# A change to a kernel

A Trainium2 kernel in raw Bass. Each change is traced through the code before it is run; then its result is given, and at the end why.

## The inputs

From the reference program:

~~~python
kernel_name = 'mk_perceiver_d1_seqx_r4_82c844'
~~~

The reference program's inputs, by name, type and shape:

~~~text
x: float32 [1, 256, 512]
ctx_2048: float32 [1, 4096, 512]
L0_xattn_Wq: float32 [512, 512]
L0_xattn_bq: float32 [512]
L0_xattn_Wkv: float32 [512, 1024]
L0_xattn_bkv: float32 [1024]
L0_xattn_Wp: float32 [512, 512]
L0_xattn_bp: float32 [512]
L0_attn_W_D_Q: float32 [512, 384]
L0_attn_W_U_Q: float32 [384, 2048]
L0_attn_W_Q_R: float32 [384, 1024]
L0_attn_W_D_KV: float32 [512, 128]
L0_attn_W_U_K: float32 [128, 2048]
L0_attn_W_K_R: float32 [512, 1024]
L0_attn_W_U_V: float32 [128, 2048]
L0_attn_W_O: float32 [2048, 512]
L0_ffn_w_gate: float32 [2048, 512]
L0_ffn_w_up: float32 [2048, 512]
L0_ffn_w_down: float32 [512, 2048]
~~~

## The kernel

This version passes the check below. Parts that the changes do not touch are left out, as marked.

~~~python
from contextlib import ExitStack
import math
import numpy as np
import concourse.bass as bass
from concourse import mybir
F32 = mybir.dt.float32
BF16 = mybir.dt.bfloat16
F16 = mybir.dt.float16
I32 = mybir.dt.int32
ALU = mybir.AluOpType
ACT = mybir.ActivationFunctionType
AX = mybir.AxisListType.X
P = 128
D = 512
N = 256
QT = N // P
M = 4096
KC = D // P
H, HD = 16, 32
G = 4
HG = H // G
TOK = 512
STEPS = M // TOK
SLOTS = 2 * HG
UNITS = H * QT
SCW = 1024
NCH = M // SCW
MAGIC = 12582912.0
EPS = 1e-5
F16_TOP = 16384.0
K_DVE = 3
# ... lines 32 to 34 left out
NH, DH, DR = 16, 128, 64
DCQ, DCV = 384, 128
QC = DCQ // P
I = 2048
IB = I // P
def build(nc, x, ctxT, wkv, bkvT, wq, bq, wp, bp, wdq, wuq, wqr, wdkv, wuk, wkr, wuv, wo,
          wg, wu, wd, ident, identb, rotate, cosT, sinT, had, out):
    with ExitStack() as es:
        sk_dram = nc.dram_tensor("key_scales", [G, P, P], F32).ap()
        ARENA = 208896 // 4
        arena = es.enter_context(nc.sbuf_tensor("arena", [P, ARENA], F32))
        top = [0]
        def at(off, shape, dt=F32):
            n = int(np.prod(shape)) * (2 if dt in (BF16, F16) else 4)
            ap = arena[:, off // 4:(off + n) // 4]
            if dt != F32:
                ap = ap.bitcast(dt)
            if len(shape) == 2:
                ap = ap.rearrange("p (a b) -> p a b", a=shape[0])
            elif len(shape) == 3:
                ap = ap.rearrange("p (a b c) -> p a b c", a=shape[0], b=shape[1])
            return ap
        def place(nbytes):
            off = top[0]
            top[0] += (nbytes + 31) // 32 * 32
            assert top[0] <= ARENA * 4, top[0]
            return off
        o_ctx = place(4 * KC * M)
        o_v32 = place(4 * M)
        o_skb = place(3 * 4 * M // 2)
# ... lines 65 to 69 left out
        o_wkv = place(4 * 2 * KC * P)
        o_k32 = place(2 * 4 * TOK)
        o_kb = place(2 * 2 * TOK)
        o_vb = place(2 * 2 * SCW)
        o_qt = place(2 * G * N)
        o_oall = place(4 * QT * D)
        EXTENTS = 2 + STEPS + 2 * (G - 1)
# ... lines 77 to 79 left out
        ctx16 = [at(o_ctx, [KC, M], F16), at(o_ctx + 2 * KC * M, [KC, M], F16)]
        stage = [at(o, [KC, TOK]) for o in (o_skb, o_skb + 8192, o_skb + 16384, o_p, o_pt)]
        wstage = [at(o_vb, [KC, P]), at(o_vb + 4 * D, [KC, P])]
        v32 = at(o_v32, [M])
        skb = at(o_skb, [3, M // 2])
# ... lines 85 to 89 left out
        w16 = [[at(o_wkv + 1024 * (2 * v + part), [KC, P], F16) for part in range(2)] for v in range(2)]
        k32 = at(o_k32, [2, TOK])
        kb = at(o_kb, [2, TOK], BF16)
        vb = at(o_vb, [2, SCW], BF16)
        qT = at(o_qt, [G, N], BF16)
        o_all = at(o_oall, [QT, D])
        wq_sb = at(o_sc, [KC, D])
        x_sb = at(o_sc + 8192, [QT, D])
        xn = at(o_sc + 12288, [QT, D])
        xnT = at(o_sc + 16384, [KC, N])
        q32 = at(o_sc + 20480, [QT, D])
        bq_sb = at(o_sc + 24576, [D])
        qb = at(o_sc + 26624, [QT, D], BF16)
        id32 = small([P])
        idb = small([P], BF16)
        bkv_sb = small([2 * G])
        stats = small([QT, 6])
        mv = small([QT, 2])
# ... lines 108 to 120 left out
        sv = small([G])
        vinv = small([G])
        smax = small([2, NCH])
        mfin = small([2])
        ebias = small([2])
        rsum = small([UNITS, 2])
        rtot = small([UNITS])
        rinv = small([UNITS])
        ps = es.enter_context(nc.psum_tensor("ps", [P, 8, 512], F32))
# ... lines 130 to 137 left out
        ld_x, ld_wq, ld_const, ld_bq = sem("ld_x"), sem("ld_wq"), sem("ld_const"), sem("ld_bq")
# ... lines 139 to 146 left out
        kproj, kevac, kx, kxu, kbr, kbt, kbe = (sem(n) for n in (
            "k_projected", "k_evacuated", "k_turned", "k_scaled", "k_rounded", "k_back", "k_stored"))
        vscale, vunit, kunit = sem("v_scales"), sem("v_units"), sem("k_units")
        vproj, vevac, vabs, vint, vtr, vst = (sem(n) for n in (
            "v_projected", "v_evacuated", "v_absmax", "v_rounded", "v_turned", "v_stored"))
        skt, sktE = sem("sk_turned"), sem("sk_evacuated")
        scs, scu, mf, eb, ex, pr = (sem(n) for n in (
# ... lines 154 to 158 left out
        mla = {}
        for name, shape in (("dq", [KC, DCQ]), ("dkv", [KC, DCV]), ("kr", [KC, NH * DR]), ("qr", [QC, NH * DR]),
                            ("uk", [NH * DH]), ("uq", [QC, NH * DH]), ("uv", [NH * DH])):
            mla[name] = at(off, shape)
            off += 4 * int(np.prod(shape))
        assert off <= o_skb
        WCH = 2048
        wg32 = at(o_ctx + 8192, [KC, I])
        wu32 = at(o_ctx + 8192 + 32768, [KC, I])
        wgb = [at(o_ctx + o, [I], BF16) for o in (0, 4096, 8192, 12288)]
# ... lines 169 to 177 stand in the diff
        qccT = at(o_skb + 26624, [4, N])
        cos_sb = at(o_skb + 30720, [N])
        sin_sb = at(o_skb + 31744, [N])
        wo_sb = at(o_skb, [NH, D])
        tt = [at(o_skb, [QT, I]), at(o_skb + 16384, [QT, I])]
        rest = o_skb + 32768
        e2 = at(rest, [2, QT, N])
        pT2 = at(rest + 4096, [2, QT, N])
        rtmp = at(rest + 8192, [2, N])
        rot_sb = at(rest + 10240, [P])
        ones = at(rest + 10752, [P])
        had_sb = at(rest + 11264, [P])
        xi = at(rest + 11776, [QT, D], BF16)
        xiT = at(rest + 13824, [KC, N], BF16)
        sil = at(rest + 15872, [4, D])
        junk = at(rest + 15872, [WCH])
        uT = at(rest + 19968, [2, 4, P])
        tiT = at(rest, [IB, N], BF16)
        xn3 = pT2.rearrange("p a b c -> p (a b c)").rearrange("p (a b) -> p a b", a=QT)
        assert rest + 24064 <= o_p and o_ctx + 73728 + 8192 <= o_skb
        qbT = at(o_p, [NH, N])
        v2 = at(o_p + 16384, [QT, NH * DH])
        kbT = at(o_p + 32768, [NH, N])
        qrT = at(o_p + 49152, [NH // 2, N])
        krT = at(o_p + 57344, [NH // 2, N])
        assert o_p + 65536 <= o_oall
        oT2 = qbT
        y_sb = at(o_p, [QT, I])
        ti = at(o_p + 16384, [QT, I], BF16)
        x1 = o_all
        nmax2 = small([2, QT])
        sum2 = small([2, QT])
        wsum = small([12])
        wmean = small([3])
        winv = small([3])
# ... lines 213 to 219 stand in the diff
        ld_wo, ld_g, ld_u = sem("ld_wo"), sem("ld_gate"), sem("ld_up")
        ld_d = [sem(f"ld_down{k}") for k in range(4)]
        oxt, oxe, wpp, oxp, x1s = (sem(n) for n in ("ox_turned", "ox_stored", "wp_scaled", "ox_projected", "x1_done"))
        pj, pja, pjd, rp, rpu = (sem(n) for n in ("job_done", "job_by_act", "job_by_dve", "rotated", "rope_done"))
        sc2, nb2, ex2, pn2, pt2, pe2, av2, as2, wo2 = (sem(n) for n in (
            "scores2", "bias2", "exp2", "p2_scaled", "p2_turned", "p2_stored", "av2", "av2_stored", "wo2_done"))
        ones_s, wgs, wum, gq = sem("ones_set"), sem("w_summed"), sem("w_mean"), sem("gate_up_rounded")
        xis, xit, xie, gp, ga, gd = (sem(n) for n in (
            "xi_done", "xi_turned", "xi_stored", "gate_up_psum", "silu_done", "gated"))
        wdclip, wdsc, wdr, wdch, tern = sem("down_clipped"), sem("down_scale"), sem("down_rounded"), sem("pool_chain"), sem("ternary_steps")
# ... lines 230 to 238 left out
        def butterflies(eng, t, cols, mark, done):
            for stage in range(4):
                src, dst = tt[stage % 2], tt[(stage + 1) % 2]
                a, b = (m[:, t, :].rearrange("p (n two m w) -> p n two m w", two=2, m=1 << stage, w=P)
                        for m in (src, dst))
                eng.tensor_tensor(b[:, :, 0, :, cols], a[:, :, 0, :, cols], a[:, :, 1, :, cols],
                                  ALU.add).then_inc(mark, 1)
# ... lines 246 to 249 left out
        def pairs(dst, w, src, kc, blocks):
            return [(dst[:, b:b + 2, :], [(lambda k, m=m: w(k, m), src, kc) for m in (b, b + 1)])
                    for b in range(0, blocks, 2)]
        def jobs():
# ... lines 254 to 257 left out
            out = [(qccT[:, 0:2, :], [(lambda k, m=m: mla["dq"][:, k, m * P:(m + 1) * P], x_of, KC) for m in (0, 1)]),
                   (qccT[:, 2:4, :], [(lambda k: mla["dq"][:, k, 2 * P:3 * P], x_of, KC),
                                      (lambda k: mla["dkv"][:, k, :], x_of, KC)])]
            out += pairs(krT, col("kr"), x_of, KC, NH // 2)
            out += pairs(qrT, col("qr"), q_of, QC, NH // 2)
            out += pairs(kbT, lambda k, m: mla["uk"][:, m * P:(m + 1) * P], c_of, 1, NH)
            out += pairs(qbT, col("uq"), q_of, QC, NH)
# ... lines 265 to 270 left out
        JOBS = jobs()
        NJ = len(JOBS)
        KR0, QR0, UK0, UQ0, V0 = 2, 6, 10, 18, 26
        NROPE = NH // 2
        need_w = {0: ["dq"], 1: ["dkv"], KR0: ["kr"], QR0: ["qr"], UK0: ["uk"], UQ0: ["uq"], V0: ["uv"]}
        block = es.enter_context(nc.Block())
        SLOT_END = UNITS + 3
        V_LAG = 3
        PRE = STEPS + V_LAG
        def tasks(s):
            g = (s + SLOTS) // SLOTS
            i = (s + SLOTS) % SLOTS
            return [(g, 2 * i), (g, 2 * i + 1)] if g < G else []
# ... lines 284 to 294 left out
        def weights_due(s):
            g, i = (s + SLOTS) // SLOTS, (s + SLOTS) % SLOTS
            if i == SLOTS // 2 - 2 and 1 <= g < G:
                return weights_extent(g, 1)
            if i == SLOTS - 2 and g + 1 < G:
# ... lines 300 to 302 left out
        def _(sp):
            sp.dma_start(x_sb, x.rearrange("(t p) d -> p t d", p=P)).then_inc(ld_x, 16)
            sp.dma_start(id32[:, :], ident).then_inc(ld_const, 16)
            sp.dma_start(idb[:, :], identb).then_inc(ld_const, 16)
            sp.dma_start(bkv_sb[:, :], bkvT).then_inc(ld_const, 16)
            for v in range(2):
                sp.dma_start(wstage[v], wkv[:, 0, v]).then_inc(ld_wkv[v], 16)
            for j in range(STEPS):
                if j == 1:
                    sp.dma_start(wq_sb, wq).then_inc(ld_wq, 16)
                    sp.dma_start(bq_sb, bq.partition_broadcast(P)).then_inc(ld_bq, 16)
                if j >= len(stage):
                    sp.wait_ge(xlo, ctx_extent(j - len(stage)) + 1)
                    sp.wait_ge(xlp, j - len(stage) + 1)
                sp.dma_start(stage[j % len(stage)],
                             ctxT.rearrange("(k p) t -> p k t", p=P)[:, :, j * TOK:(j + 1) * TOK]
                             ).then_inc(ld_ctx[j], 16)
            for g in range(G):
                if g + 1 < G:
                    sp.wait_ge(kproj, STEPS * (g + 1))
                    if g:
                        sp.wait_ge(vtr, NCH * g)
                    sp.dma_start(wstage[0], wkv[:, g + 1, 0]).then_inc(ld_wkv[0], 16)
                sp.wait_ge(sktE, g + 1)
                sp.dma_start(sk_dram[g], skT[:, :]).then_inc(st_sk, 16)
                sp.wait_ge(st_sk, 16 * (g + 1))
                for hh in range(HG):
                    for half in range(2):
                        n = skb_half(HG * g + hh, half)
                        if n == 0:
                            sp.wait_ge(xlo, ctx_extent(STEPS))
                            sp.wait_ge(xlp, STEPS)
                        if n >= 3:
                            h3, f3 = (n - 3) // 2, (n - 3) % 2
                            sp.wait_ge(scu, NCH * (2 * h3 + 1) + 2 * f3 + 2)
                        src = sk_dram[g].rearrange("(h t) p -> h (t p)", h=HG)[
                            hh:hh + 1, half * (M // 2):(half + 1) * (M // 2)]
                        sp.dma_start(skb[:, n % 3], src.partition_broadcast(P)).then_inc(ld_skb[n % 3], 16)
                    if hh == 1 and g + 1 < G:
                        sp.wait_ge(vproj, STEPS * (g + 1))
# ... lines 343 to 351 stand in the diff
            sp.wait_ge(rpu, NROPE)
            sp.dma_start(wo_sb, wo).then_inc(ld_wo, 16)
            sp.dma_start(wu32, wu).then_inc(ld_u, 16)
            for k in range(4):
                sp.wait_ge(tern, 3 * (KC if k < 3 else KC + 2))
                sp.dma_start(wd32[k], wd[:, k]).then_inc(ld_d[k], 16)
            for t in range(QT):
                sp.wait_ge(fin, t + 1)
                sp.dma_start(out.rearrange("(t p) d -> t p d", p=P)[t], x1[:, t, :]).then_inc(st_out, 16)
            sp.wait_ge(st_out, 16 * QT)
# ... lines 362 to 367 left out
        def p_bank(u, q):
            return 5 if u >= UNITS - SLOTS and q % 2 else 4
        @block.tensor
        def _(pe):
            pe.wait_ge(ld_const, 48)
# ... lines 373 to 376 left out
            def turn_latents():
                for t in range(QT):
                    pe.wait_ge(s_xn, t + 1)
                    for k in range(KC):
                        last = pe.transpose(ps[:, t, k * P:(k + 1) * P], xn[:, t, k * P:(k + 1) * P], id32[:, :])
                    last.then_inc(s_xnT, 1)
            def project_queries(t):
                pe.wait_ge(ld_wq, 16)
                pe.wait_ge(s_xnTe, QT)
                for k in range(KC):
                    last = pe.matmul(ps[:, t, :], xnT[:, k, t * P:(t + 1) * P], wq_sb[:, k, :],
                                     start=(k == 0), stop=(k == KC - 1))
                last.then_inc(s_q, 1)
            def turn_queries():
                pe.wait_ge(s_qb, QT)
                pe.wait_ge(xs, ctx_extent(STEPS))
                for t in range(QT):
                    for g in range(G):
                        last = pe.transpose(ps[:, 2, :].bitcast(BF16)[:, (t * G + g) * P:(t * G + g + 1) * P],
                                            qb[:, t, g * P:(g + 1) * P], idb[:, :])
                last.then_inc(s_qT, 1)
            def project(g, t, ks):
# ... lines 399 to 409 left out
                for k in ks:
                    for i, (wpart, cpart) in enumerate(((0, 0), (0, 1), (1, 0))):
                        last = pe.matmul(ps[:, bank, :], w16[v][wpart][:, k, :], ctx16[cpart][:, k, tok],
                                         start=(k == 0 and i == 0), stop=(k == KC - 1 and i == 2))
                if ks[-1] == KC - 1:
                    last.then_inc(vproj if v else kproj, 1)
                    read[bank] = (vevac if v else kevac, g * STEPS + j + 1)
            def spread_max(e):
                if e is None:
                    return
                pe.wait_ge(xm, e + 1)
                if e < 2 + STEPS:
                    if e:
                        pe.wait_ge(xs, e)
                    dst = ps[:, 2, 0:P]
                else:
                    free(6)
                    dst = ps[:, 6, 0:P]
                    read[6] = (xs, e + 1)
                pe.matmul(dst, xmax[:, e:e + 1].broadcast_to([P, P]), id32[:, :], start=True,
# ... lines 430 to 444 left out
            def turn_back(g, j):
# ... lines 446 to 453 left out
                last.then_inc(kbt, 1)
# ... lines 455 to 461 left out
            def scores(u, c):
                h, t = u // QT, u % QT
                g, r = h // HG, 32 * (h % HG)
                n = u * NCH + c
                if u == 0 and c == 0:
                    pe.wait_ge(s_qTe, 1)
                if n >= 2:
                    pe.wait_ge(scu, n - 1)
                elif n == 1:
# ... lines 471 to 478 left out
            def turn_p(u, q):
                if q % 2 == 0:
                    pe.wait_ge(pr, 2 * u + q // 2 + 1)
# ... lines 482 to 488 left out
            def values(u):
# ... lines 490 to 494 left out
                pe.wait_ge(vst, NCH * (g + 1))
# ... lines 496 to 500 left out
            def turn_values(g, c):
                free(6)
                pe.wait_ge(vint, NCH * g + c + 1)
# ... lines 504 to 506 left out
                last.then_inc(vtr, 1)
                read[6] = (vst, NCH * g + c + 1)
# ... lines 509 to 514 left out
            for i in range(PRE):
                spread_ctx(i + 1)
                turn_keys(0, i - 1)
                if i < STEPS:
                    project(0, i, range(KC))
                turn_back(0, i - 2)
                if i >= V_LAG:
                    project(0, STEPS + i - V_LAG, range(KC))
# ... lines 523 to 526 left out
            for s in range(SLOT_END):
                todo = tasks(s)
                now = 0 <= s < UNITS
                late = 0 <= s - 2 < UNITS
# ... lines 531 to 537 left out
                if 0 <= s - 3 < UNITS:
# ... lines 539 to 553 left out
                if first is not None:
# ... lines 555 to 564 left out
                if first is not None:
# ... lines 566 to 574 left out
            for t in range(QT):
                pe.wait_ge(pvu, UNITS)
                for g in range(G):
                    last = pe.transpose(ps[:, t, g * P:(g + 1) * P], o_all[:, t, g * P:(g + 1) * P], id32[:, :])
                last.then_inc(oxt, 1)
            pe.wait_ge(wpp, G)
            for t in range(QT):
                pe.wait_ge(oxe, t + 1)
                for g in range(G):
                    last = pe.matmul(ps[:, 2 + t, :], oTx[:, g, t * P:(t + 1) * P], wp_sb[:, g, :],
                                     start=(g == 0), stop=(g == G - 1))
                last.then_inc(oxp, 1)
            for t in range(QT):
                pe.wait_ge(s_xn, QT + t + 1)
                for k in range(KC):
                    last = pe.transpose(ps[:, 4 + t, k * P:(k + 1) * P], xn2[:, t, k * P:(k + 1) * P], id32[:, :])
                last.then_inc(s_xnT, 1)
            pe.wait_ge(s_xnTe, 2 * QT)
            pe.wait_ge(ld_rope, 48)
            for n, (dst, products) in enumerate(JOBS):
# ... lines 595 to 608 left out
                if r is not None:
# ... lines 610 to 612 left out
                    for b in range(2):
                        last = pe.matmul(ps[:, 6 + r % 2, b * N:(b + 1) * N], rot_sb, rope_raw(r)[:, b, :],
# ... lines 615 to 618 left out
            def scores2(h):
# ... lines 620 to 624 left out
                for t in range(QT):
                    o = ps[:, h % 2, t * N:(t + 1) * N]
# ... lines 627 to 630 left out
            def turn2(h):
# ... lines 632 to 634 left out
                for kt in range(QT):
                    for t in range(QT):
                        last = pe.transpose(ps[:, 2 + h % 2, kt * N + t * P:kt * N + (t + 1) * P],
                                            e2[:, h % 2, t, kt * P:(kt + 1) * P], id32[:, :])
                last.then_inc(pt2, 1)
            def values2(h):
                pe.wait_ge(pe2, h + 1)
                if h >= 2:
                    pe.wait_ge(as2, h - 1)
                for kt in range(QT):
                    last = pe.matmul(ps[:, 4 + h % 2, 0:N], v2[:, kt, h * DH:(h + 1) * DH], pT2[:, h % 2, kt, :],
                                     start=(kt == 0), stop=(kt == QT - 1))
                if h in MEAN_AT:
# ... lines 648 to 654 stand in the diff
                if h == 0:
                    pe.wait_ge(ld_wo, 16)
                for t in range(QT):
                    pe.matmul(ps[:, 6 + t, :], oT2[:, h, t * P:(t + 1) * P], wo_sb[:, h, :],
                              start=(h == 0), stop=(h == NH - 1)).then_inc(wo2, 1)
            for i in range(NH + 3):
                if i < NH:
                    scores2(i)
                if 0 <= i - 1 < NH:
                    turn2(i - 1)
                if 0 <= i - 2 < NH:
                    values2(i - 2)
                if 0 <= i - 3 < NH:
                    project2(i - 3)
            pe.wait_ge(ld_const, 64)
            for t in range(QT):
                pe.wait_ge(xis, t + 1)
                for k in range(KC):
# ... lines 673 to 677 left out
            for n in range(QT * 4):
# ... lines 679 to 681 left out
                for b, w in ((0, wgb), (1, wub)):
                    for k in range(KC):
                        last = pe.matmul(ps[:, 4 * b + n % 4, :], xiT[:, k, t * P:(t + 1) * P],
                                         w[k][:, c * 512:(c + 1) * 512], start=(k == 0), stop=(k == KC - 1))
                last.then_inc(gp, 1)
            def hadamard(n):
# ... lines 688 to 690 left out
                for b in range(4):
                    last = pe.matmul(ps[:, 6 + n % 2, b * P:(b + 1) * P], uT[:, n % 2, b, :], had_sb,
                                     start=True, stop=True)
                last.then_inc(hp, 1)
            def down(t):
# ... lines 696 to 698 left out
                for b in range(IB):
                    last = pe.matmul(ps[:, 2 + t, :], tiT[:, b, t * P:(t + 1) * P],
                                     wdb[b // 4][:, (b % 4) * D:(b % 4 + 1) * D], start=(b == 0), stop=(b == IB - 1))
# ... lines 702 to 724 left out
                hadamard(4 * t + 3)
            for t in range(QT):
                turn_ti(t)
                down(t)
        @block.vector
        def _(dve):
            linked = [0]
            def link(ins):
                linked[0] += 1
                ins.then_inc(chain, 1)
# ... lines 735 to 744 stand in the diff
                for t in range(QT):
                    dve.tensor_scalar(dst[:, t, :], src[:, t, :], mv[:, t, 0:1], rstd[:, t:t + 1],
                                      ALU.subtract, ALU.mult).then_inc(s_xn, 1)
            def round_queries():
                dve.wait_ge(ld_bq, 16)
                for t in range(QT):
                    hs = slice(t * H, (t + 1) * H)
                    dve.wait_ge(s_q, t + 1)
                    link(dve.tensor_tensor(q32[:, t, :], ps[:, t, :], bq_sb, ALU.add))
                    link(dve.tensor_scalar(q32[:, t, :], q32[:, t, :], HD ** -0.5, None, ALU.mult))
                    heads = q32[:, t, :].rearrange("p (h d) -> p h d", h=H)
                    link(dve.tensor_reduce(qmax[:, hs], heads, AX, ALU.max, apply_absolute_value=True))
                    link(dve.tensor_scalar(sq[:, hs], qmax[:, hs], 1.0 / 127.0, 1e-8, ALU.mult, ALU.max))
                    link(dve.reciprocal(qinv[:, hs], sq[:, hs]))
                    link(dve.tensor_scalar(nsq[:, hs], sq[:, hs], -1.0, None, ALU.mult))
                    link(dve.tensor_tensor(heads, heads, qinv[:, hs].unsqueeze(2).broadcast_to([P, H, HD]),
# ... lines 761 to 766 left out
            def key_max(g, j):
# ... lines 768 to 773 left out
                dve.tensor_reduce(scale_place(j), turned_keys(n), AX, ALU.max,
# ... lines 775 to 793 left out
            def max_values(g, j):
# ... lines 795 to 797 left out
                dve.tensor_reduce(vmax[:, j:j + 1], v32[:, j * TOK:(j + 1) * TOK], AX, ALU.max,
                                  apply_absolute_value=True).then_inc(vabs, 1)
                if j == STEPS - 1:
                    dve.wait_ge(vabs, STEPS * (g + 1))
                    link(dve.tensor_reduce(sv[:, g:g + 1], vmax[:, :], AX, ALU.max))
                    link(dve.tensor_scalar(sv[:, g:g + 1], sv[:, g:g + 1], 1.0 / 127.0, 1e-8, ALU.mult, ALU.max))
                    dve.reciprocal(vinv[:, g:g + 1], sv[:, g:g + 1]).then_inc(vscale, 1)
            def scale_scores(u, c):
                h, n = u // QT, u * NCH + c
# ... lines 807 to 809 left out
                if c == 0 and u >= 2:
                    dve.wait_ge(pr, 2 * (u - 1))
# ... lines 812 to 814 left out
                dve.tensor_tensor_reduce(
# ... lines 816 to 818 left out
                    smax[:, u % 2, c:c + 1]).then_inc(scu, 1)
            def score_max(u):
                dve.wait_ge(scu, (u + 1) * NCH)
                dve.tensor_reduce(mfin[:, u % 2:u % 2 + 1], smax[:, u % 2, :], AX, ALU.max).then_inc(mf, 1)
            def exp_bias(u):
# ... lines 824 to 827 left out
                dve.tensor_scalar(ebias[:, u % 2:u % 2 + 1], mfin[:, u % 2:u % 2 + 1], nsq[:, i:i + 1], LN255,
                                  ALU.mult, ALU.add).then_inc(eb, 1)
            def exp_sum(u):
                dve.tensor_tensor(rtot[:, u:u + 1], rsum[:, u, 0:1], rsum[:, u, 1:2], ALU.add).then_inc(rt, 1)
# ... lines 832 to 834 left out
            def round_p(u, half):
# ... lines 836 to 839 left out
                round_to(p_int[:, part], sc[:, u % 2, part], pr)
# ... lines 841 to 853 left out
            def absmax(e):
                if 2 <= e < 2 + STEPS:
                    dve.wait_ge(ld_ctx[e - 2], 16)
                elif e < 2:
# ... lines 858 to 860 left out
                dve.tensor_reduce(xmax[:, e:e + 1], extent(e)[0].rearrange("p a b -> p (a b)"), AX, ALU.max,
                                  apply_absolute_value=True).then_inc(xm, 1)
            def split_scale(e):
                src = ps[:, 2 if e < 2 + STEPS else 6, 0:P]
                dve.wait_ge(xr_, e + 1)
                link(dve.tensor_reduce(xunit[:, e:e + 1], src, AX, ALU.max))
                link(dve.tensor_scalar(xunit[:, e:e + 1], xunit[:, e:e + 1], TINY, 1.0 / F16_TOP, ALU.max, ALU.mult))
                ins = dve.reciprocal(xscale[:, e:e + 1], xunit[:, e:e + 1])
                if 2 <= e < 2 + STEPS:
                    ins = dve.tensor_scalar(unscale[:, 0:2, e - 2], xunit[:, 0:2], xunit[:, e:e + 1], None, ALU.mult)
                elif e >= 2:
                    row = (e - STEPS) % 4
                    ins = dve.tensor_scalar(unscale[:, row, :], xunit[:, 2:2 + STEPS], xunit[:, e:e + 1], None, ALU.mult)
                ins.then_inc(xs, 1)
            def low_part(e):
                src, (high, low) = extent(e)
                ks = slice(0, K_DVE if 2 <= e < 2 + STEPS else KC)
                dve.wait_ge(xhi, e + 1)
                dve.scalar_tensor_tensor(low[:, ks], src[:, ks], xscale[:, e:e + 1], high[:, ks], ALU.mult,
# ... lines 880 to 889 left out
            layernorm(x_sb, xn, 0)
# ... lines 891 to 906 left out
            for s in range(SLOT_END):
                todo = tasks(s)
                now = 0 <= s < UNITS
                late = 0 <= s - 2 < UNITS
# ... lines 911 to 914 left out
                if 0 <= s - 3 < UNITS:
# ... lines 916 to 923 left out
                if weights_due(s - 1) is not None:
# ... lines 925 to 936 left out
                if weights_due(s) is not None:
                    absmax(weights_due(s))
                key_units(g, t0)
                if 0 <= s - 1 < UNITS:
                    round_p(s - 1, 0)
                    round_p(s - 1, 1)
                    exp_sum(s - 1)
                    out_scale(s - 1)
                max_values(g, t0 - STEPS)
                if t0 == 2 * STEPS - 2:
                    max_values(g, STEPS - 1)
            dve.wait_ge(ld_wp, 32)
            dve.wait_ge(ld_xr, 16)
            for g in range(G):
# ... lines 951 to 960 stand in the diff
                dve.wait_ge(rp, r + 1)
                link(dve.tensor_tensor(rtmp, ps[:, 6 + r % 2, :].rearrange("p (a b) -> p a b", a=2),
                                       sin_sb.unsqueeze(1).broadcast_to([P, 2, N]), ALU.mult))
                link(dve.tensor_tensor(raw, raw, cos_sb.unsqueeze(1).broadcast_to([P, 2, N]), ALU.mult))
                link(dve.tensor_tensor(raw, raw, rtmp, ALU.add))
                dve.sem_inc(rpu, 1)
            for n in range(NJ):
                dst, products = JOBS[n]
                if n % 2:
                    dve.wait_ge(pj, n + 1)
                    if len(products) == 2:
                        dve.tensor_copy(dst, ps[:, n % 6, :].rearrange("p (a b) -> p a b", a=2)).then_inc(pjd, 1)
                    else:
                        dve.tensor_copy(dst, ps[:, n % 6, :]).then_inc(pjd, 1)
                if n == UQ0 - 1:
                    dve.wait_ge(ld_rope, 48)
                if rope_after(n) is not None:
                    rope(rope_after(n))
            def ternary(i):
                c, step = i // 3, i % 3
                a, k = c // KC, c % KC
                w = (wg32, wu32)[a][:, k, :]
                if i:
                    dve.wait_ge(tern, i)
                if i % 12 == 0:
                    dve.wait_ge(wgs, 4 * (a + 1))
                if step == 0:
                    dve.tensor_scalar(w, w, winv[:, a:a + 1], MAGIC, ALU.mult, ALU.add).then_inc(tern, 1)
                elif step == 1:
                    dve.tensor_scalar(w, w, MAGIC + 1.0, MAGIC - 1.0, ALU.min, ALU.max).then_inc(tern, 1)
                else:
                    dve.tensor_scalar((wgb, wub)[a][k], w, -MAGIC, None, ALU.add).then_inc(tern, 1)
# ... lines 993 to 998 stand in the diff
                    dve.wait_ge(ex2, h + 1)
                    link(dve.reciprocal(sum2[:, h % 2, :], sum2[:, h % 2, :]))
                    for t in range(QT):
                        ins = dve.tensor_scalar(e2[:, h % 2, t, :], e2[:, h % 2, t, :], sum2[:, h % 2, t:t + 1],
                                                None, ALU.mult)
                    ins.then_inc(pn2, 1)
                if i < NH:
                    dve.wait_ge(sc2, i + 1)
                    if i >= 2:
                        dve.wait_ge(ex2, i - 1)
                    link(dve.tensor_reduce(nmax2[:, i % 2, :], ps[:, i % 2, :].rearrange("p (t k) -> p t k", t=QT),
# ... lines 1010 to 1033 stand in the diff
            def to_units(src, t):
# ... lines 1035 to 1045 stand in the diff
            link(ins)
            scales_of(slice(0, QT))
            for t in range(QT):
                ins = to_units(xn3[:, t, :], t)
            link(ins)
            for t in range(QT):
                clip(xi[:, t, :], xn3[:, t, :]).then_inc(xis, 1)
            for a in range(2):
# ... lines 1054 to 1059 stand in the diff
                dve.scalar_tensor_tensor(tt[0][:, t, c * 512:(c + 1) * 512], ps[:, 4 + n % 4, :],
                                         deq[:, 1, t:t + 1], sil[:, n % 4, :], ALU.mult, ALU.mult).then_inc(gd, 1)
            for t in range(QT):
                for c in range(4):
                    gated(4 * t + c)
                dve.wait_ge(gd, 4 * t + 4)
                butterflies(dve, t, slice(0, BF), bfd, fw)
            for t in range(QT):
                dve.wait_ge(ye, 4 * t + 4)
                link(dve.tensor_reduce(amax[:, t:t + 1], y_sb[:, t, :], AX, ALU.max, apply_absolute_value=True))
                scales_of(slice(t, t + 1))
                link(to_units(y_sb[:, t, :], t))
# ... lines 1072 to 1074 left out
                link(dve.tensor_scalar(deq[:, 2, t:t + 1], amax[:, t:t + 1], wmean[:, 2:3], None, ALU.mult))
            for t in range(QT):
                dve.wait_ge(dn, t + 1)
                dve.scalar_tensor_tensor(x1[:, t, :], ps[:, 2 + t, :], deq[:, 2, t:t + 1], x1[:, t, :],
                                         ALU.mult, ALU.add).then_inc(fin, 1)
        @block.gpsimd
        def _(pool):
            def low_part(j):
                e = ctx_extent(j)
                src, high, low = (m[:, K_DVE:] for m in (extent(e)[0], *extent(e)[1]))
                pool.wait_ge(xhi, e + 1)
                pool.tensor_scalar(src, src, xscale[:, e:e + 1], 0.0, ALU.mult, ALU.add).then_inc(xlu, 1)
                pool.wait_ge(xlu, j + 1)
                pool.tensor_tensor(low, src, high, ALU.subtract).then_inc(xlp, 1)
            def split_weights(e):
                if e is None:
                    return
                src, (high, low) = extent(e)
                n = e - STEPS - 2
                pool.wait_ge(xs, e + 1)
                pool.tensor_scalar(high, src, xscale[:, e:e + 1], 0.0, ALU.mult, ALU.add).then_inc(xwh, 1)
                pool.wait_ge(xwh, 2 * n + 1)
                pool.tensor_scalar(src, src, xscale[:, e:e + 1], 0.0, ALU.mult, ALU.add).then_inc(xwh, 1)
                pool.wait_ge(xwh, 2 * n + 2)
                pool.tensor_tensor(low, src, high, ALU.subtract).then_inc(xwl, 1)
            def round_keys(g, j):
# ... lines 1101 to 1105 left out
                pool.tensor_scalar(k, k, 1.0, MAGIC, ALU.mult, ALU.add).then_inc(kunit, 1)
                pool.wait_ge(kunit, n + 1)
                if n >= 2:
                    pool.wait_ge(kbt, n - 1)
                pool.tensor_scalar(kb[:, n % 2, :], k, 1.0, -MAGIC, ALU.mult, ALU.add).then_inc(kbr, 1)
            def round_values(g, c):
                n = NCH * g + c
                v = v32[:, c * SCW:(c + 1) * SCW]
                pool.wait_ge(vscale, g + 1)
                pool.tensor_scalar(v, v, vinv[:, g:g + 1], MAGIC, ALU.mult, ALU.add).then_inc(vunit, 1)
                pool.wait_ge(vunit, n + 1)
                if c == 0 and g + 1 < G:
                    pool.wait_ge(xwl, weights_extent(g + 1, 0) - STEPS - 1)
                if n >= 2:
                    pool.wait_ge(vtr, n - 1)
                pool.tensor_scalar(vb[:, c % 2, :], v, 1.0, -MAGIC, ALU.mult, ALU.add).then_inc(vint, 1)
# ... lines 1122 to 1126 left out
            for s in range(SLOT_END):
                split_weights(weights_due(s - 1))
                todo = tasks(s)
                if 0 <= s < UNITS and s % SLOTS == 0:
# ... lines 1131 to 1135 left out
                if 0 <= s < UNITS and s % SLOTS == 0:
                    round_values(s // SLOTS, 3)
            pool.wait_ge(wdsc, 1)
            for k in range(5):
                if k < 4:
                    pool.tensor_scalar(wd32[k], wd32[k], winv[:, 2:3], MAGIC, ALU.mult, ALU.add).then_inc(wdch, 1)
                if k:
                    pool.wait_ge(wdclip, k)
                    pool.wait_ge(tern, 3 * (KC + (3 if k < 3 else 4)))
                    pool.tensor_scalar(wdb[k - 1], wd32[k - 1], 1.0, -MAGIC, ALU.mult, ALU.add).then_inc(wdr, 1)
# ... lines 1146 to 1149 left out
        def _(act):
# ... lines 1151 to 1153 left out
            def store_latents():
                for t in range(QT):
                    act.wait_ge(s_xnT, t + 1)
                    act.activation(xnT[:, :, t * P:(t + 1) * P], ps[:, t, :].rearrange("p (k a) -> p k a", k=KC),
                                   ACT.Copy).then_inc(s_xnTe, 1)
            def store_queries():
                act.wait_ge(s_qT, 1)
                act.activation(qT.rearrange("p g (t a) -> p g t a", t=QT),
                               ps[:, 2, :].bitcast(BF16).rearrange("p (t g a) -> p g t a", t=QT, g=G),
                               ACT.Copy).then_inc(s_qTe, 1)
            def store_projection(g, t):
# ... lines 1165 to 1173 left out
                else:
                    act.wait_ge(vproj, n + 1)
                    if g and j == 0:
                        act.wait_ge(vint, NCH * g)
                    act.activation(v32[:, j * TOK:(j + 1) * TOK], ps[:, bank, :], ACT.Identity,
                                   scale=unscale[:, 2 * (g % 2) + 1, j:j + 1],
                                   bias=bkv_sb[:, G + g:G + g + 1]).then_inc(vevac, 1)
            def store_keys(g, t):
                if 2 <= t <= STEPS + 1:
                    act.wait_ge(kbt, g * STEPS + t - 1)
                    if g >= 2 and t == 2:
                        act.wait_ge(scs, NCH * SLOTS * (g - 1))
# ... lines 1186 to 1204 left out
            def store_values(g, c):
                act.wait_ge(vtr, NCH * g + c + 1)
# ... lines 1207 to 1210 left out
            def high_part(e):
                src, (high, low) = extent(e)
                act.wait_ge(xs, e + 1)
                act.activation(high, src, ACT.Copy, scale=xscale[:, e:e + 1]).then_inc(xhi, 1)
# ... lines 1215 to 1232 left out
            for s in range(SLOT_END):
                todo = tasks(s)
                now = 0 <= s < UNITS
                late = 0 <= s - 2 < UNITS
                if 0 <= s - 1 < UNITS:
# ... lines 1238 to 1244 left out
                    store_values(s // SLOTS, 2 * (s % SLOTS))
                if todo:
                    store_keys(*todo[0])
                if late:
                    store_pT(s - 2, 2)
                if now and s % SLOTS < 2:
                    store_values(s // SLOTS, 2 * (s % SLOTS) + 1)
                if late:
                    store_pT(s - 2, 3)
                if todo:
# ... lines 1255 to 1269 stand in the diff
                               ACT.Copy).then_inc(oxe, 1)
            std(1)
            for t in range(QT):
                act.wait_ge(s_xnT, QT + t + 1)
                act.activation(xnT2[:, :, t * P:(t + 1) * P], ps[:, 4 + t, :].rearrange("p (k a) -> p k a", k=KC),
                               ACT.Copy).then_inc(s_xnTe, 1)
            def abs_sum(w, column):
                if column:
                    act.wait_ge(wgs, column)
                act.activation(junk, w, ACT.Abs, accum_out=wsum[:, column:column + 1]).then_inc(wgs, 1)
            for n in range(0, NJ, 2):
                dst, products = JOBS[n]
                act.wait_ge(pj, n + 1)
                if len(products) == 2:
                    act.activation(dst, ps[:, n % 6, :].rearrange("p (a b) -> p a b", a=2), ACT.Copy).then_inc(pja, 1)
                else:
                    act.activation(dst, ps[:, n % 6, :], ACT.Copy).then_inc(pja, 1)
                if n in (V0 - 2, V0):
                    act.wait_ge(ld_g, 16)
                    abs_sum(wg32[:, (n - V0 + 2) // 2, :], (n - V0 + 2) // 2)
            for i in range(NH + 1):
                if i < NH:
# ... lines 1292 to 1294 left out
                    for t in range(QT):
                        ins = act.activation(e2[:, i % 2, t, :], ps[:, i % 2, t * N:(t + 1) * N], ACT.Exp,
                                             bias=nmax2[:, i % 2, t:t + 1], scale=DH ** -0.5,
                                             accum_out=sum2[:, i % 2, t:t + 1])
                    ins.then_inc(ex2, 1)
                h = i - 1
                if h >= 0:
                    act.wait_ge(pt2, h + 1)
                    if h >= 2:
                        act.wait_ge(av2, h - 1)
                    act.activation(pT2[:, h % 2, :, :], ps[:, 2 + h % 2, :].rearrange("p (a b) -> p a b", a=QT),
# ... lines 1306 to 1317 stand in the diff
                act.activation(xiT[:, :, t * P:(t + 1) * P],
                               ps[:, 4 + t, :].bitcast(BF16)[:, 0:D].rearrange("p (k a) -> p k a", k=KC),
                               ACT.Copy).then_inc(xie, 1)
            act.wait_ge(wum, 1)
            for n in range(QT * 4):
                act.wait_ge(gp, n + 1)
                if n >= 4:
                    act.wait_ge(gd, n - 3)
                act.activation(sil[:, n % 4, :], ps[:, n % 4, :], ACT.Silu,
                               scale=deq[:, 0, n // 4:n // 4 + 1]).then_inc(ga, 1)
            def store_y(n):
# ... lines 1329 to 1346 left out
def constants():
    f = np.float32
    inv = (1.0 / f(10000.0) ** (np.arange(0, DR, 2, dtype=f) / f(DR))).astype(f)
    ang = np.arange(N, dtype=f)[:, None] * inv[None, :]
    cos = np.concatenate([np.cos(ang)] * 4, -1).astype(f).T
    sin = np.concatenate([np.sin(ang)] * 4, -1).astype(f).T
    rotate = np.zeros((P, P), f)
    for m in range(P):
        if m % DR < DR // 2:
            rotate[m + DR // 2, m] = -1.0
        else:
            rotate[m - DR // 2, m] = 1.0
    had = np.ones((1, 1), f)
    while had.shape[0] < P:
        had = np.block([[had, had], [had, -had]])
    eye = np.eye(P, dtype=f)
    return dict(ident=eye, rotate=rotate, cosT=np.ascontiguousarray(cos), sinT=np.ascontiguousarray(sin), had=had)
def kernel(x, ctx_2048, L0_xattn_Wq, L0_xattn_bq, L0_xattn_Wkv, L0_xattn_bkv, L0_xattn_Wp, L0_xattn_bp,
# ... lines 1365 to 1373 left out
    wkv = np.asarray(L0_xattn_Wkv).reshape(KC, P, 2, G, P).transpose(1, 3, 2, 0, 4)
    arrays = dict(
        x=np.asarray(x)[0], ctxT=np.ascontiguousarray(np.asarray(ctx_2048)[0].T),
        wkv=np.ascontiguousarray(wkv), bkvT=np.ascontiguousarray(np.asarray(L0_xattn_bkv).reshape(2 * G, P).T),
        wq=rows(L0_xattn_Wq), bq=np.asarray(L0_xattn_bq), wp=rows(L0_xattn_Wp), bp=np.asarray(L0_xattn_bp),
# ... lines 1379 to 1382 left out
        identb=c["ident"].astype(ml_dtypes.bfloat16), rotate=c["rotate"], cosT=c["cosT"], sinT=c["sinT"],
        had=c["had"])
    nc = bacc.Bacc("TRN2", target_bir_lowering=False, num_devices=1)
    ins, fed = {}, {}
    for name, a in arrays.items():
        a = np.ascontiguousarray(a)
        fed["in_" + name] = a
        ins[name] = nc.dram_tensor("in_" + name, a.shape, mybir.dt.from_np(a.dtype), kind="ExternalInput").ap()
    out = nc.dram_tensor("out_y", (N, D), F32, kind="ExternalOutput").ap()
    build(nc, out=out, **ins)
    r = run_bass_kernel_spmd(nc, [fed], core_ids=[0])
    return r.results[0]["out_y"].reshape(1, N, D)
~~~

## The check

Each version is built for the chip and then run in the instruction-level simulator with its race detector on. The run must end, and the outputs must be finite and agree with the reference within bounds. A version can fail by a data race, a semaphore race, a deadlock, NaN or inf, wrong values, a read of memory that it has not written, or a refusal by the build. The simulator fills memory that was never written with NaN and refuses most reads of bytes that still belong to an earlier tile. The race detector takes semaphore waits and drains, with what follows from them, as order. Queue order serves between TensorE's matmuls and transposes, except in the row-tile case below; on another engine it does not order a compute instruction's write after an earlier compute instruction's read, whatever the distance. It also counts as data races, when nothing orders them, two engines on one PSUM bank and 32-partition quadrant, reads included; two matmuls from different row tiles of one tiling mode into one bank and quadrant; and two Pool instructions in which different Q7 cores both read or both write the same 16 partitions, the cores being counted from each operand's start partition. A wait on an engine's compute instruction covers its earlier compute instructions. Most reads of SBUF or PSUM bytes last written under another tensor's name are refused, padding included.

## Change 1, to the kernel above

~~~diff
--- before.py
+++ after.py
@@ -169,9 +169,10 @@
         wub = [at(o_ctx + o, [I], BF16) for o in (73728, 77824, 40960, 45056)]
         wdb = [at(o_ctx + 57344 + 4096 * k, [WCH], BF16) for k in range(4)]
         wd32 = [at(o_ctx + o, [WCH]) for o in (16384, 24576, 32768, 49152)]
-        wp_sb = at(o_skb, [G, D])
-        bp_sb = at(o_skb + 8192, [D])
-        xr = at(o_skb + 10240, [QT, D])
+        wp_sb = at(o_wkv, [G, D])
+        xr = at(o_k32 + 4096, [QT, D])
+        bp_sb = at(o_k32 + 8192, [D])
+        assert o_k32 == o_wkv + 4096 and o_k32 + 10240 <= o_qt
         oTx = at(o_skb + 14336, [G, N])
         xn2 = at(o_skb + 18432, [QT, D])
         xnT2 = at(o_skb + 22528, [KC, N])
@@ -213,7 +214,7 @@
         amax = small([QT])
         ascale = small([QT])
         deq = small([3, QT])
-        MEAN_AT = (0, 6, 12)
+        MEAN_AT = (0, 10, 15)
         BF = 92
         ld_a = {n: sem("ld_w_" + n) for n in mla}
         ld_xr, ld_wp, ld_rope = sem("ld_xr"), sem("ld_wp"), sem("ld_rope")
@@ -343,9 +344,21 @@
                         sp.wait_ge(vtr, NCH * (g + 1))
                         sp.dma_start(wstage[1], wkv[:, g + 1, 1]).then_inc(ld_wkv[1], 16)
             sp.wait_ge(vproj, STEPS * G)
+            sp.wait_ge(vtr, NCH * G)
+            sp.wait_ge(kbt, STEPS * G)
+            sp.dma_start(xr, x.rearrange("(t p) d -> p t d", p=P)).then_inc(ld_xr, 16)
+            sp.dma_start(wp_sb, wp).then_inc(ld_wp, 16)
+            sp.dma_start(bp_sb, bp.partition_broadcast(P)).then_inc(ld_wp, 16)
+            sp.wait_ge(vproj, STEPS * G)
             sp.wait_ge(vint, NCH * G)
             for name, src in (("dq", wdq), ("dkv", wdkv), ("kr", wkr), ("qr", wqr), ("uk", wuk), ("uq", wuq), ("uv", wuv)):
                 sp.dma_start(mla[name], src).then_inc(ld_a[name], 16)
+            sp.wait_ge(scu, UNITS * NCH)
+            sp.dma_start(cos_sb, cosT).then_inc(ld_rope, 16)
+            sp.dma_start(sin_sb, sinT).then_inc(ld_rope, 16)
+            sp.wait_ge(pr, 2 * UNITS)
+            sp.dma_start(rot_sb, rotate).then_inc(ld_rope, 16)
+            sp.dma_start(had_sb, had).then_inc(ld_const, 16)
             sp.wait_ge(pj, UQ0)
             sp.dma_start(wg32, wg).then_inc(ld_g, 16)
             sp.wait_ge(pj, NJ)
@@ -648,7 +661,7 @@
                     a = MEAN_AT.index(h)
                     pe.wait_ge(wgs, 4 * (a + 1))
                     pe.wait_ge(ones_s, 1)
-                    last = pe.matmul(ps[:, 4, N:N + 4], ones, wsum[:, 4 * a:4 * a + 4], start=True, stop=True)
+                    last = pe.matmul(ps[:, 4 + h % 2, N:N + 4], ones, wsum[:, 4 * a:4 * a + 4], start=True, stop=True)
                 last.then_inc(av2, 1)
             def project2(h):
                 pe.wait_ge(as2, h + 1)
@@ -735,10 +748,13 @@
                 dve.wait_ge(chain, linked[0])
             def round_to(dst, src, mark):
                 dve.tensor_scalar(dst, src, MAGIC, -MAGIC, ALU.add, ALU.add).then_inc(mark, 1)
-            def layernorm(src, dst, n):
+            def layernorm(src, dst, n, make=None):
                 for t in range(QT):
+                    if make:
+                        link(make(t))
                     link(dve.bn_stats(stats[:, t, :], src[:, t, :]))
-                    link(dve.bn_aggr(mv[:, t, :], stats[:, t, :]))
+                    ins = dve.bn_aggr(mv[:, t, :], stats[:, t, :])
+                link(ins)
                 dve.tensor_scalar(rstd[:, :], mv[:, :, 1], EPS, None, ALU.add).then_inc(s_var, 1)
                 dve.wait_ge(s_std, n + 1)
                 link(dve.reciprocal(rstd[:, :], rstd[:, :]))
@@ -951,10 +967,10 @@
                 dve.tensor_scalar(wp_sb[:, g, :], wp_sb[:, g, :], sv[:, g:g + 1], None, ALU.mult).then_inc(wpp, 1)
             for t in range(QT):
                 link(dve.tensor_tensor(xr[:, t, :], xr[:, t, :], bp_sb, ALU.add))
-            for t in range(QT):
+            def residual(t):
                 dve.wait_ge(oxp, t + 1)
-                link(dve.tensor_tensor(x1[:, t, :], ps[:, 2 + t, :], xr[:, t, :], ALU.add))
-            layernorm(x1, xn2, 1)
+                return dve.tensor_tensor(x1[:, t, :], ps[:, 2 + t, :], xr[:, t, :], ALU.add)
+            layernorm(x1, xn2, 1, residual)
             dve.memset(ones, 1.0).then_inc(ones_s, 1)
             def rope(r):
                 raw = rope_raw(r)
@@ -993,6 +1009,11 @@
             def mean_of(a, total):
                 link(dve.tensor_scalar(wmean[:, a:a + 1], total, 1.0 / (I * D), EPS, ALU.mult, ALU.max))
                 link(dve.reciprocal(winv[:, a:a + 1], wmean[:, a:a + 1]))
+            def tern_at(i):
+                return i - 3 if 3 <= i < 9 else i - 6 if 12 <= i < 18 else None
+            def clip_down(k):
+                dve.wait_ge(wdch, k + 1)
+                dve.tensor_scalar(wd32[k], wd32[k], MAGIC + 1.0, MAGIC - 1.0, ALU.min, ALU.max).then_inc(wdclip, 1)
             for i in range(NH + 3):
                 h = i - 1
                 if 0 <= h < NH:
@@ -1010,24 +1031,20 @@
                                            AX, ALU.max))
                     dve.tensor_scalar(nmax2[:, i % 2, :], nmax2[:, i % 2, :], -DH ** -0.5, None,
                                       ALU.mult).then_inc(nb2, 1)
-                if 3 <= i < 15:
-                    ternary(2 * (i - 3))
+                if tern_at(i) is not None:
+                    ternary(2 * tern_at(i))
                 h = i - 2
                 if 0 <= h < NH:
                     dve.wait_ge(av2, h + 1)
                     if h in MEAN_AT:
                         a = MEAN_AT.index(h)
-                        link(dve.tensor_reduce(wmean[:, a:a + 1], ps[:, 4, N:N + 4], AX, ALU.add))
+                        link(dve.tensor_reduce(wmean[:, a:a + 1], ps[:, 4 + h % 2, N:N + 4], AX, ALU.add))
                         mean_of(a, wmean[:, a:a + 1])
                         if a == 2:
                             dve.sem_inc(wdsc, 1)
                     dve.tensor_copy(oT2[:, h, :], ps[:, 4 + h % 2, 0:N]).then_inc(as2, 1)
-                if 3 <= i < 15:
-                    ternary(2 * (i - 3) + 1)
-                if i >= NH - 1:
-                    k = i - (NH - 1)
-                    dve.wait_ge(wdch, k + 1)
-                    dve.tensor_scalar(wd32[k], wd32[k], MAGIC + 1.0, MAGIC - 1.0, ALU.min, ALU.max).then_inc(wdclip, 1)
+                if tern_at(i) is not None:
+                    ternary(2 * tern_at(i) + 1)
             def scales_of(c):
                 link(dve.tensor_scalar(amax[:, c], amax[:, c], EPS, 1.0 / 128.0, ALU.max, ALU.mult))
                 link(dve.reciprocal(ascale[:, c], amax[:, c]))
@@ -1035,11 +1052,10 @@
                 return dve.tensor_scalar(src, src, ascale[:, t:t + 1], MAGIC, ALU.mult, ALU.add)
             def clip(dst, src):
                 return dve.tensor_scalar(dst, src, MAGIC + 127.0, -MAGIC, ALU.min, ALU.add)
-            dve.wait_ge(wo2, QT * NH)
-            for t in range(QT):
-                ins = dve.tensor_tensor(x1[:, t, :], x1[:, t, :], ps[:, 6 + t, :], ALU.add)
-            link(ins)
-            layernorm(x1, xn3, 2)
+            def residual2(t):
+                dve.wait_ge(wo2, QT * (NH - 1) + t + 1)
+                return dve.tensor_tensor(x1[:, t, :], x1[:, t, :], ps[:, 6 + t, :], ALU.add)
+            layernorm(x1, xn3, 2, residual2)
             dve.wait_ge(s_xn, 3 * QT)
             for t in range(QT):
                 ins = dve.tensor_reduce(amax[:, t:t + 1], xn3[:, t, :], AX, ALU.max, apply_absolute_value=True)
@@ -1054,6 +1070,8 @@
                 ins = dve.tensor_scalar(deq[:, a, :], amax[:, :], wmean[:, a:a + 1], None, ALU.mult)
             link(ins)
             dve.sem_inc(wum, 1)
+            for k in range(4):
+                clip_down(k)
             def gated(n):
                 t, c = n // 4, n % 4
                 dve.wait_ge(ga, n + 1)
@@ -1255,15 +1273,6 @@
                     store_projection(*todo[1])
                 if todo:
                     store_keys(*todo[1])
-            act.wait_ge(scu, UNITS * NCH)
-            act.dma_start(xr, x.rearrange("(t p) d -> p t d", p=P)).then_inc(ld_xr, 16)
-            act.dma_start(wp_sb, wp).then_inc(ld_wp, 16)
-            act.dma_start(bp_sb, bp.partition_broadcast(P)).then_inc(ld_wp, 16)
-            act.dma_start(cos_sb, cosT).then_inc(ld_rope, 16)
-            act.dma_start(sin_sb, sinT).then_inc(ld_rope, 16)
-            act.wait_ge(pr, 2 * UNITS)
-            act.dma_start(rot_sb, rotate).then_inc(ld_rope, 16)
-            act.dma_start(had_sb, had).then_inc(ld_const, 16)
             for t in range(QT):
                 act.wait_ge(oxt, t + 1)
                 act.activation(oTx[:, :, t * P:(t + 1) * P], ps[:, t, :].rearrange("p (k a) -> p k a", k=G),
@@ -1306,12 +1315,13 @@
                                    ACT.Copy).then_inc(pe2, 1)
                 if i < 2:
                     abs_sum(wg32[:, 2 + i, :], 2 + i)
-                elif 3 <= i < 7:
+                elif 7 <= i < 11:
                     act.wait_ge(ld_u, 16)
-                    abs_sum(wu32[:, i - 3, :], KC + i - 3)
-                elif 10 <= i < 14:
-                    act.wait_ge(ld_d[i - 10], 16)
-                    abs_sum(wd32[i - 10], 2 * KC + i - 10)
+                    abs_sum(wu32[:, i - 7, :], KC + i - 7)
+                elif i in (11, 12, 13, 16):
+                    k = min(i - 11, 3)
+                    act.wait_ge(ld_d[k], 16)
+                    abs_sum(wd32[k], 2 * KC + k)
             std(2)
             for t in range(QT):
                 act.wait_ge(xit, t + 1)
~~~

### Trace

1. Hunks in order.
 - `wp_sb`, `xr`, `bp_sb` move from `o_skb` to `o_wkv` and `o_k32`.
 - `MEAN_AT` goes from (0, 6, 12) to (0, 10, 15).
 - SP takes over the loads of `xr`, `wp_sb`, `bp_sb`, `cos_sb`, `sin_sb`, `rot_sb` and `had_sb`. Semaphores are `ld_xr`, `ld_wp`, `ld_rope`, `ld_const`.
 - The mean matmul goes to bank `4 + h % 2`.
 - `layernorm` gains `make` and links only the last `bn_aggr`.
 - `residual` is folded into `layernorm`.
 - `tern_at` and `clip_down` are defined.
 - The DVE head loop has a new ternary schedule, and the `wd32` clips leave it.
 - `residual2` waits on `wo2` per tile.
 - `clip_down` runs after `wum`.
 - ACT loses its DMAs and their waits on `scu` and `pr`.
 - `abs_sum` of `wu32` moves to i = 7..10, and that of `wd32` to 11, 12, 13, 16.

2. Placement. `w16` takes 4096 bytes at `o_wkv`, `k32` 4096, `kb` 2048, `vb` 4096. `wp_sb` has 8192 bytes, covering `w16` and `k32`. `xr` takes 4096 bytes from `o_k32 + 4096`, which is `kb` and the first half of `vb`. `bp_sb` takes the last 2048 of `vb`, ending at `o_k32 + 10240`, where `qT` begins. The asserts hold.

3. Are the old readers finished? SP waits for `vproj` at `STEPS * G`, `vtr` at `NCH * G` and `kbt` at `STEPS * G`. PE's `vtr` follows its reads of `vb`; `kbt` follows its reads of `kb`. Pool wrote `kb` from `k32` before `kbr`, and the projections that read `w16` come before the transposes. The left-out part of `turn_keys` and `key_units` cannot be read in full, but the rounding chain leads into `kbt`. All are arrays of the one `arena`, so no other tensor's name is involved.

4. ACT lost `act.wait_ge(scu, UNITS * NCH)`. Its next write is `oTx` at `o_skb + 14336`, inside the old `skb`. It waits for `oxt`, and PE raises `oxt` only after `pe.wait_ge(pvu, UNITS)`, which depends on the last scores having been consumed. The order survives. The rope loads keep `scu` and `pr` on SP, and SP's later `pj` waits depend on PE reaching `ld_rope` 48, which has been issued before them.

5. `layernorm`. For each t, `make` is linked, then `bn_stats` is linked, then `bn_aggr` is issued. After the loop `link(ins)` waits for the second `bn_aggr`, and a wait on an engine's compute instruction covers its earlier compute instructions, so `mv` of both tiles is ready. `residual2` waits for `QT * (NH - 1) + t + 1` = 31 and 32. `project2(15)` raises `wo2` to 31 with bank 6 and to 32 with bank 7, so DVE reads bank 6 while PE may write only bank 7. The Trainium skill's PSUM page puts the hazard at one bank and quadrant, so different banks are safe.

6. Mean matmul bank. h = 0 and 10 give bank 4; h = 15 gives bank 5, columns 256..259. The group of `values2(h)` in the same bank has stopped before this `start=True`, so clearing the bits spoils no open sum. DVE reads after `av2`, in bank `4 + h % 2` as well. The buffers agree.

7. Sums. `values2(10)` needs `wgs` 8. ACT makes sums 5 to 8 at i = 7..10 after `ld_u`. `values2(15)` needs `wgs` 12; ACT makes the twelfth at i = 16, just after `pe2` 16. Before that `ld_d[3]` needs `tern` 18.

8. Ternary counts. `tern_at(3..8)` = 0..5, so `ternary(0..11)` run at i = 3..8. `tern_at(12..17)` = 6..11, so `ternary(12..23)` run at i = 12..17. `tern` reaches 12 at i = 8, freeing `wd32[0..2]`, and 18 at i = 14, freeing `wd32[3]` (offset 49152, the row of `wu32` k = 1). ACT at i = 16 waits for a load that can issue, so there is no cycle here.

9. Is `winv` ready for each half? For `wg`, `mean_of(0, ...)` runs at h = 0, which is i = 2, and `ternary(0)` at i = 3. In order. For `wu`, `mean_of(1, ...)` runs at h = `MEAN_AT[1]` = 10. In the DVE loop `h = i - 2`, so this is i = 12.

10. Trip i = 12 in code order: the normalisation of h = 11; the maxima of scores 12; then `if tern_at(i) is not None: ternary(2 * tern_at(i))`, which is `ternary(12)`; only then the `h = i - 2` block with `mean_of`. `ternary(12)` has c = 4, a = 1, k = 0, step 0, so it issues `dve.tensor_scalar(w, w, winv[:, a:a + 1], MAGIC, ...)` and reads `winv[:, 1:2]`.

11. Does any line hold it back or write the column before? Its waits are `tern` 12 and, as 12 % 12 == 0, `wgs` 8. The second says that the ACT sums exist, not that DVE turned them into `winv`. The only writer of that column is `link(dve.reciprocal(winv[:, a:a + 1], ...))` in `mean_of(1)`, later on the same in-order queue. With the old numbers h = 6 was i = 8 and `ternary(12)` was i = 9, so the order was right there and is reversed here.

12. What is read? `winv = small([3])` has its own bytes, and column 1 has no earlier printed write, so it holds the NaN fill. The product with row 0 of `wu32` takes that column as its factor in the whole [128, 2048] row. `ternary(13)` sits after the mean in the same trip and only clips; `ternary(15)` and later read a written `winv`. So one quarter of the up weights is spoiled and feeds the gate and up matmuls.

13. Could that be a race or hang instead? The write of `winv[:, 1]` after the read follows two linked instructions in `mean_of` and the reduce, and waiting for their `chain` covers the earlier `ternary(12)`. No race. `wgs` 8 is reached by ACT at i = 10, which needs nothing from DVE past trip 12, so the read really happens.

14. Tail. Pool's first `wd32` instruction waits for `wdsc`, raised at i = 17. It then waits for `wdclip` k; `clip_down(k - 1)` waits for `wdch` k, already issued. No cycle.

15. Forecast: the relocated loads, banks and waits hold. The fault is certain on every schedule: `ternary(12)` multiplies by `winv[:, 1:2]` before its reciprocal is made. It is a read of a never-written column, which holds the NaN fill; the guess is that it shows first as NaN on the way, and reporting it as an unwritten read is the nearest alternative.

Verdict before the run: it produces NaN or inf (chance of passing: 3 in 100).

### Result

The version failed with a data race.

~~~text
RaceCondition: Single-core race (core 0)
WRITE(arena) without proper synchronization with prior op WRITE(arena) which is Activation instruction #278, but this WRITE is only synchronized with Activation instructions through #277. The current op is SDMA packets on HWDGE queue of SP (qSPDynamicHW) engines 0,1,2,3,4,5,6,7,8,9,10,11,12,13,14,15 (#68 on engine 0).
Prior Instruction I-8409 : ACT Activation wait:S[exp_bias]>=31 out=[dt.float32@arena_set+26624:[[52224, 128], [1, 2048]], dt.float32@small24_set+60:[[64, 128], [1, 1]]] in=[dt.float32@arena_set+26624:[[52224, 128], [1, 2048]], dt.float32@small23_set:[[2, 128], [1, 1]], dt.float32@small8_set+15:[[32, 128], [1, 1]], 0] func=ActivationFunctionType.Exp  update:S[exp_done]++1
Current Instruction I-182 :  SP DMACopy wait:S[scores_scaled]>=128 out=[dt.float32@arena_set+28160:[[52224, 128], [1, 256]]] in=[dt.float32@in_cosT_set:[[256, 128], [1, 256]]] queue=qSPDynamicHW mode=Copy oob_is_err=True cce_op=AluOpType.bypass single_packet=False ant_dge_precooked=True  update:S[ld_rope]+=16
~~~

## Trying a fix

The SP load of `cos_sb` (I-182) writes 256 floats from arena 28160, inside floats 26624 to 28673 that ACT's exp (I-8409, first half of unit 30, `exp_bias` >= 31) writes. SP waits only for `scores_scaled` >= 128. Scaling unit 31 waits for `pr` 60, so it covers rounding only through unit 29. The change set this off by moving the load from ACT, behind its slots, to SP. `sin_sb`, 256 floats further on, has the same gap. Rounding reads each exp result and raises `pr`, so the wait for 64, already used before `rot_sb`, must precede both loads. It likely waits for `ex` in a left-out line. Separately, steps 9 to 12 hold: `winv[:, 1:2]` is read at i = 12 before its mean, so that mean must move to h = 9.

~~~diff
--- before.py
+++ after.py
@@ -215,5 +215,5 @@
         ascale = small([QT])
         deq = small([3, QT])
-        MEAN_AT = (0, 10, 15)
+        MEAN_AT = (0, 9, 15)
         BF = 92
         ld_a = {n: sem("ld_w_" + n) for n in mla}
@@ -355,7 +355,7 @@
                 sp.dma_start(mla[name], src).then_inc(ld_a[name], 16)
             sp.wait_ge(scu, UNITS * NCH)
+            sp.wait_ge(pr, 2 * UNITS)
             sp.dma_start(cos_sb, cosT).then_inc(ld_rope, 16)
             sp.dma_start(sin_sb, sinT).then_inc(ld_rope, 16)
-            sp.wait_ge(pr, 2 * UNITS)
             sp.dma_start(rot_sb, rotate).then_inc(ld_rope, 16)
             sp.dma_start(had_sb, had).then_inc(ld_const, 16)
~~~

`pr` 64 puts both loads after the last rounding, and no earlier stage needs them. With h = 9 the up mean falls in trip 11, one before `ternary(12)`. PE needs `wgs` 8 there, which ACT reaches at i = 10 without anything from that product, so no cycle forms; bank 5 is chosen alike by PE and DVE. The remaining risk is another order that the removed ACT waits gave, in a left-out line. Chance of passing: 84 in 100.

The patched version passed the check.

The run bears out the wait and shows no further fault; the patched version was not run on a chip. It cures the race. Both tables lie in the first half of the even unit's scores, so 61 would already cover unit 30's rounding of them; 64 also orders the loads after the second half of unit 30 and after unit 31. "26624 to 28673" should end at 28671. "steps 9 to 12 hold" goes too far: `wgb` is untouched. The `ex` wait was a guess at a left-out line. No run tested `MEAN_AT` alone; `tern_at` could start later instead.

## Why change 1 failed

The rule: before a DMA overwrites a buffer that another engine's compute instructions use, waits or drains, with what follows from them, must order its issuing queue behind the last use of those bytes. It comes from the check, where only waits, drains and what follows from them order two engines. A chip is exposed too: the Trainium skill's overview calls unsynchronised concurrent access a real hazard, and the table or the probabilities could be overwritten (not run).

Before the change the loads stood on ACT behind its slot loop. That loop stores unit 31's turned probabilities, fed by `turn_p`, whose printed wait `pe.wait_ge(pr, 2 * u + q // 2 + 1)` reaches 64. This likely gave the missing order.

The trace in hindsight. Step 4 went wrong. It says "The rope loads keep `scu` and `pr` on SP", but in the diff `cos_sb` and `sin_sb` stand between the two waits and have only `scu`. It placed `oTx` in the old `skb` but never placed `cos_sb`, whose offset of 30720 exceeds the 24576 bytes of `skb`. The old ACT block had the same two waits in the same order, so comparing the waits alone could not show the difference; the position after the slot loop did.

The fault of steps 10 and 11 stands in the code: `ternary(12)` at i = 12 precedes `mean_of(1, ...)`. The patched version makes that mean at i = 11, so it lacks the fault. No run showed its effect, and this phase comes later than the race. Step 12 overstates its reach: the spoiled row goes to `wub[0]`, which only the up matmuls read, not the gate matmuls, and whether NaN survives the clip is not settled. Step 15 is false where it says that the relocated loads and waits hold, and its forecast of NaN as the first report did not come true.

To carry over. When DMA loads move to another engine's queue, place each destination in bytes, list every earlier user of those bytes, and check that the new queue's waits cover all of them, including order the old queue had from waits in the code before the block.
